# A change to a kernel

A Trainium2 kernel in raw Bass. Each change is traced through the code before it is run; then its result is given, and at the end why.

## The inputs

From the reference program:

~~~python
kernel_name = 'mk_decoder_preln_d4_seqx_r8_9e159d'
~~~

The reference program's inputs, by name, type and shape:

~~~text
x: float32 [8, 256, 128]
ctx_1024: float32 [8, 64, 128]
mask_1xSxS2_if1: int32 [1, 256, 64]
L0_attn_Wq: float32 [128, 128]
L0_attn_Wk: float32 [128, 128]
L0_attn_Wv: float32 [128, 128]
L0_attn_Wo: float32 [128, 128]
L0_attn_norm_w: float32 [16]
L0_xattn_Wq: float32 [128, 128]
L0_xattn_bq: float32 [128]
L0_xattn_Wk: float32 [128, 128]
L0_xattn_bk: float32 [128]
L0_xattn_Wv: float32 [128, 128]
L0_xattn_bv: float32 [128]
L0_xattn_Wo: float32 [128, 128]
L0_xattn_bo: float32 [128]
L0_ffn_weight: float32 [128, 128]
L0_ffn_bias: float32 [128]
L1_attn_W_kv: float32 [128, 32]
L1_attn_g_kv: float32 [32]
L1_attn_W_kdec: float32 [32, 128]
L1_attn_W_vdec: float32 [32, 128]
L1_attn_W_q: float32 [128, 64]
L1_attn_W_qdec: float32 [64, 128]
L1_attn_W_krope: float32 [128, 512]
L1_attn_W_qrope: float32 [64, 512]
L1_attn_W_o: float32 [128, 128]
L1_ffn_centroids: float32 [16, 128]
L1_ffn_expert_biases: float32 [16]
L1_ffn_Wr: float32 [16, 128, 128]
L1_ffn_br: float32 [16, 128]
L1_ffn_Ws: float32 [2, 128, 128]
L1_ffn_bs: float32 [2, 128]
L2_attn_q_proj_weight: float32 [128, 128]
L2_attn_k_proj_weight: float32 [128, 128]
L2_attn_v_proj_weight: float32 [128, 128]
L2_attn_o_proj_weight: float32 [128, 128]
L2_xattn_Wq: float32 [128, 128]
L2_xattn_bq: float32 [128]
L2_xattn_Wk: float32 [128, 128]
L2_xattn_bk: float32 [128]
L2_xattn_Wv: float32 [128, 128]
L2_xattn_bv: float32 [128]
L2_xattn_Wo: float32 [128, 128]
L2_xattn_bo: float32 [128]
L2_ffn_router_w: float32 [64, 128]
L2_ffn_e_bias: float32 [64]
L2_ffn_gate_w: float32 [64, 128, 64]
L2_ffn_up_w: float32 [64, 128, 64]
L2_ffn_down_w: float32 [64, 64, 128]
L2_ffn_sh_gate_w: float32 [128, 256]
L2_ffn_sh_up_w: float32 [128, 256]
L2_ffn_sh_down_w: float32 [256, 128]
L3_attn_wq: float32 [128, 128]
L3_attn_wk: float32 [128, 128]
L3_attn_wv: float32 [128, 128]
L3_attn_wo: float32 [128, 128]
L3_attn_norm1_w: float32 [128]
L3_attn_norm2_w: float32 [128]
L3_attn_w1: float32 [512, 128]
L3_attn_w2: float32 [128, 512]
L3_attn_w3: float32 [512, 128]
L3_xattn_Wq: float32 [128, 128]
L3_xattn_bq: float32 [128]
L3_xattn_Aq: float32 [16, 128]
L3_xattn_Bq: float32 [128, 16]
L3_xattn_Wf: float32 [256, 128]
L3_xattn_bf: float32 [256]
L3_xattn_Af: float32 [16, 128]
L3_xattn_Bf: float32 [256, 16]
L3_xattn_Wp: float32 [128, 128]
L3_xattn_bp: float32 [128]
L3_xattn_Ap: float32 [16, 128]
L3_xattn_Bp: float32 [128, 16]
L3_ffn_Wr: float32 [8, 128]
L3_ffn_W1: float32 [8, 512, 128]
L3_ffn_b1: float32 [8, 512]
L3_ffn_W2: float32 [8, 128, 512]
L3_ffn_b2: float32 [8, 128]
~~~

## The kernel

This version passes the check below. Parts that the changes do not touch are left out, as marked.

~~~python
from contextlib import ExitStack, contextmanager
import numpy as np
# ... lines 3 to 8 stand in the diff
ACT = mybir.ActivationFunctionType
X = mybir.AxisListType.X
ds = bass.ds
P = 128
B = 8
S = 256
T = S // P
TILES = B * T
C = 64
NEG = -1.0e30
LN_EPS = 1e-5
class Steps:
    def __init__(self, eng, sem, turn, per_turn):
        self.eng, self.sem, self.turn, self.per_turn, self.n = eng, sem, turn, per_turn, 0
    def done(self, instruction):
        instruction.then_inc(self.sem, 1)
        self.n += 1
    def settle(self):
        self.eng.wait_ge(self.sem, self.turn * self.per_turn + self.n)
    def close(self):
        assert self.n == self.per_turn, (self.n, self.per_turn)
@contextmanager
def layer(nc, name):
    with ExitStack() as own:
        sems = []
        def sem(what):
            sems.append(own.enter_context(nc.semaphore(f"{name}_{what}")))
            return sems[-1]
        def sb(what, shape, dtype=F32):
            return own.enter_context(nc.sbuf_tensor(f"{name}_{what}", shape, dtype))
# ... lines 39 to 50 left out
    for _ in range(3):
# ... lines 52 to 59 left out
    own = Steps(dve, sem, 0, NORM_STEPS)
# ... lines 61 to 88 left out
def linear_attention(nc, net):
    H, D, G = 8, 16, 2
    J = H // G
    w = net.weights["L0_attn"]
    ident, tril_kq = net.ident, net.tril_kq
    ps = net.psum
    with layer(nc, "l0a") as (sem, sb):
        h = sb("h", [P, T, P])
        h_ready, norm_step = sem("h_ready"), sem("norm_step")
        hT = sb("hT", [P, S])
# ... lines 99 to 128 left out
            def _(pool):
                pool.memset(qT[:], 0.0).then_inc(cleared, 1)
                pool.memset(v1[:], 0.0).then_inc(cleared, 1)
                pool.wait_ge(cleared, 2)
                pool.memset(v1[:, :, :, D:D + 1], 1.0).then_inc(cleared, 1)
# ... lines 134 to 245 left out
    def turn(b, behind=True, ahead=True):
        for lead, step in steps:
# ... lines 248 to 250 left out
    for lead, step in steps:
        if lead > 0:
            step(0)
    turn(0, behind=False)
# ... lines 255 to 257 left out
    for lead, step in steps:
        if lead < 0:
            step(B - 1)
def is_first(b):
    return isinstance(b, int) and b == 0
# ... lines 263 to 276 left out
        self.net, self.w = net, net.weights[name]
# ... lines 278 to 280 left out
        self.hT = sb("hT", [P, S])
# ... lines 282 to 292 left out
        self.step, self.tok_ready = sem("prep_step"), sem("tok_ready")
        self.per_turn = 4 + (T + 3 if self.rope else 0)
# ... lines 295 to 322 left out
        own = Steps(dve, self.step, b, self.per_turn)
# ... lines 324 to 362 left out
def self_attention(nc, net, name, Projections, finish, finish_steps, before=None):
    w = net.weights[name]
    ident, ident_bf = net.ident, net.ident_bf
    ps = net.psum
# ... lines 367 to 384 left out
        tok_psum, operands = sem("tok_psum"), sem("operands")
# ... lines 386 to 399 left out
        def chunk(i):
            per = wide
            n, part = i // per, i % per
            pairs = PAIRS // per
            return n, part * pairs, pairs
# ... lines 405 to 505 left out
                def rows_turn(b):
                    pe.wait_ge(oT_ready, b + 1)
                    for t in range(T):
                        for g in range(4):
                            last = pe.transpose(oTT_ps[:, t, g * P:(g + 1) * P], oT[:, g, t * P:(t + 1) * P], ident)
                    last.then_inc(oTT_psum, 1)
# ... lines 512 to 579 left out
                def rows_turn(b):
                    dve.wait_ge(oTT_psum, b + 1)
                    ov = oTT_ps.rearrange("p t (h e) -> p (t h) e", e=32)
                    dve.reciprocal(rden[:], ov[:, :, D8:D8 + 1]).then_inc(inverted, 1)
                    dve.wait_ge(inverted, b + 1)
                    dve.tensor_tensor(o[:], ov[:, :, 0:D8], rden[:].to_broadcast([P, T * H16, D8]), ALU.mult).then_inc(on_ready, 1)
# ... lines 586 to 604 left out
def cross_attention(nc, net, name):
# ... lines 606 to 608 left out
    R = 16
    ident, ident_bf = net.ident, net.ident_bf
    ps = net.psum
    with layer(nc, name) as (sem, sb):
        norm_step, cleared = sem("norm_step"), sem("cleared")
        h, hT = sb("h", [P, T, P]), sb("hT", [P, S])
        low = sb("low", [R, B * C])
# ... lines 616 to 645 left out
        with nc.Block() as block:
# ... lines 647 to 670 left out
            def _(pe):
# ... lines 672 to 738 left out
                def rows_turn(b):
                    pe.wait_ge(oT_ready, b + 1)
                    for t in range(T):
                        for a in range(2):
                            last = pe.transpose(oTT_ps[:, (2 * t + a) * P:(2 * t + a + 1) * P], oT[:, a, t * P:(t + 1) * P], ident)
                    last.then_inc(oTT_psum, 1)
# ... lines 745 to 803 left out
            def _(dve):
# ... lines 805 to 812 left out
                def score_turn(b):
                    for t in range(T):
                        dve.wait_ge(s1_psum, T * b + t + 1)
                        dve.tensor_reduce(nmax[:, t, :], slot(t).rearrange("p a (h c) -> p (a h) c", c=C), X, ALU.max,
                                          negate=True).then_inc(s1_read, 1)
                    dve.wait_ge(s1_read, T * (b + 1))
                    split_maxima(dve, b, nmax, nrest, mparts, m_step, m_ready)
                def rows_turn(b):
                    dve.wait_ge(oTT_psum, b + 1)
                    ov = oTT_ps.rearrange("p (g e) -> p g e", e=32)
                    dve.reciprocal(rden[:], ov[:, :, 2 * D8:2 * D8 + 2]).then_inc(inverted, 1)
                    dve.wait_ge(inverted, b + 1)
                    dve.tensor_tensor(o[:], ov[:, :, 0:2 * D8].rearrange("p g (j d) -> p g j d", j=2),
                                      rden[:].unsqueeze(3).to_broadcast([P, T * PAIRS, 2, D8]), ALU.mult).then_inc(on_ready, 1)
# ... lines 827 to 834 left out
def l3_cross(nc, net):
# ... lines 836 to 849 stand in the diff
        self.found = sb("found", [P, T, 8])
        self.left = sb("left", [P, T, E + 8])
        self.taken = sb("taken", [P, T, E])
        self.weights = sb("weights", [P, T, E])
        if groups:
            self.best = sb("best", [P, T, groups, 8])
            self.gseen, self.gleft = sb("gseen", [P, T, groups + 8]), sb("gleft", [P, T, groups + 8])
# ... lines 857 to 869 stand in the diff
    def constants(self, pool):
        pool.memset(self.seen[:], -BIG).then_inc(self.set_up, 1)
        pool.memset(self.found[:], -BIG).then_inc(self.set_up, 1)
        if self.groups:
            pool.memset(self.gseen[:], -BIG).then_inc(self.set_up, 1)
# ... lines 875 to 897 stand in the diff
            own.settle()
            own.done(dve.tensor_tensor(self.gseen[:, :, 0:self.groups], self.best[:, :, :, 0], self.best[:, :, :, 1], ALU.add))
# ... lines 900 to 905 left out
            own.done(dve.tensor_tensor(grouped, grouped, self.open[:].unsqueeze(3).to_broadcast([P, T, self.groups, width]), ALU.mult))
            own.settle()
# ... lines 908 to 930 stand in the diff
            own.settle()
            own.done(dve.tensor_scalar(self.total[:], self.total[:], self.normed, None, ALU.add))
# ... lines 933 to 935 left out
            dve.tensor_tensor(self.weights[:], self.weights[:], self.total[:].unsqueeze(2).to_broadcast([P, T, E]),
                              ALU.mult).then_inc(self.routed, 1)
        else:
            dve.sem_inc(self.routed, 1)
        self.steps = own.n
# ... lines 941 to 952 stand in the diff
    ident = net.ident
    per_group = {"gated": 2, "gelu": 1, "linear": 1}[kind]
    N_GROUPS = E // per_group
    unit = {"gated": 3 * P, "gelu": 2 * P, "linear": P}[kind]
    y_ps = ps[:, 0:CHUNKS, :].rearrange("p a c -> p (a c)")
# ... lines 958 to 964 stand in the diff
            router = Router(name, w, E, take, groups, normed, sem, sb)
        norm_step, h_ready, hT_psum, hT_ready, all_ready = (
            sem("norm_step"), sem("h_ready"), sem("hT_psum"), sem("hT_ready"), sem("all_ready"))
        wT_psum, wT_ready, w_stored = sem("wT_psum"), sem("wT_ready"), sem("w_stored")
        hT_ps, logits_ps, wT_ps = ps[:, 0, 0:S], ps[:, 1, 0:T * E], ps[0:max(E, 1), 2, 0:S]
        logits = logits_ps.rearrange("p (t e) -> p t e", t=T) if E else None
        with nc.Block() as block:
            if E:
                @block.sync
                def _(sp):
                    sp.wait_ge(wT_ready, B)
                    sp.dma_start(net.scratch[0:E, :], wT[:]).then_inc(w_stored, 16)
                    sp.wait_ge(w_stored, 16)
            @block.gpsimd
# ... lines 979 to 991 stand in the diff
                        last = pe.transpose(hT_ps[:, t * P:(t + 1) * P], h[:, t, :], ident)
# ... lines 993 to 1015 stand in the diff
                if rows:
                    rows.scales(dve, norm_step)
                else:
# ... lines 1019 to 1055 stand in the diff
                def _(sp):
                    def load(group, k):
                        sp.dma_start(wt[k][:].unsqueeze(1), net.expert_dram[name][:, ds(group, 1), :]).then_inc(wt_loaded[k], 16)
                        for j in range(per_group):
                            part = P // per_group
                            sp.dma_start(spread[k][j * part:(j + 1) * part, :],
                                         net.scratch[ds(group * per_group + j, 1), :].partition_broadcast(part)
# ... lines 1063 to 1089 stand in the diff
                if kind == "linear":
# ... lines 1091 to 1216 stand in the diff
        tail_steps = RESIDUAL_STEPS + (1 if rows else 0)
        with nc.Block() as block:
            @block.tensor
            def _(pe):
                with pe.Fori(0, B) as b:
                    pe.wait_ge(yT_ready, b + 1)
                    pe.wait_ge(tail_step, tail_steps * b)
                    for t in range(T):
                        last = pe.transpose(rows_ps[:, t * P:(t + 1) * P], yT[:, t * P:(t + 1) * P], ident)
                    last.then_inc(y_psum, 1)
            @block.scalar
            def _(act):
                with act.Fori(0, B) as b:
                    act.wait_ge(y_psum, b)
                    if kind == "linear":
                        act.activation(yT[:], y_ps[:, ds(b * S, S)], ACT.Identity, bias=shared_bias[:]).then_inc(yT_ready, 1)
                    else:
                        act.copy(yT[:], y_ps[:, ds(b * S, S)]).then_inc(yT_ready, 1)
# ... lines 1235 to 1251 left out
def whole_cross(nc, net, name):
# ... lines 1253 to 1255 left out
    ident = net.ident
    ps = net.psum
    with layer(nc, name) as (sem, sb):
        norm_step = sem("norm_step")
        h, hT = sb("h", [P, T, P]), sb("hT", [P, S])
# ... lines 1261 to 1266 left out
        nmax, total = sb("nmax", [P, T]), sb("total", [P, T])
# ... lines 1268 to 1277 left out
        pT_ps, o_ps, y_ps = ps[0:C, 3, 0:S], ps[:, 4, 0:S], ps[:, 5, 0:T * P]
        last_use = o_psum if projected else y_psum
        with nc.Block() as block:
            @block.gpsimd
            def _(pool):
                if projected:
                    pool.wait_ge(v_ready, B)
                with pool.Fori(0, B) as b:
                    pool.wait_ge(last_use, b)
                    pool.tensor_copy(vb[:].unsqueeze(1), v[:, ds(b, 1), :]).then_inc(vb_ready, 1)
            @block.tensor
            def _(pe):
# ... lines 1290 to 1303 left out
                def query_turn(b):
                    if projected:
                        pe.wait_ge(hT_ready, b + 1)
                        pe.matmul(q_ps, w["Wq"], hT[:], start=True, stop=True).then_inc(q_psum, 1)
                def score_turn(b):
                    pe.wait_ge(q_ready if projected else hT_ready, b + 1)
                    for t in range(T):
                        last = pe.matmul(s_ps[:, t * C:(t + 1) * C], qT[:, t * P:(t + 1) * P], kT[:, ds(b * C, C)], start=True, stop=True)
                    last.then_inc(s_psum, 1)
# ... lines 1313 to 1319 stand in the diff
                    pe.wait_ge(vb_ready, b + 1)
                    pe.wait_ge(tail_step, tail_steps * b)
# ... lines 1322 to 1361 left out
            def _(dve):
# ... lines 1363 to 1375 left out
                def score_turn(b):
                    own = Steps(dve, s_step, b, 2)
                    dve.wait_ge(s_psum, b + 1)
                    scores = s_ps.rearrange("p (t c) -> p t c", t=T)
# ... lines 1380 to 1419 left out
def quantised_linear(nc, net):
    w = net.weights["L0_ffn"]
    ps = net.psum
    FP8_MAX = 448.0
    RMAX = bass.bass_isa.ReduceOp.max
    with layer(nc, "L0_ffn") as (sem, sb):
# ... lines 1426 to 1435 left out
        norm_step, h_ready, max_step, scale_step, amax_ready, all_ready = (
# ... lines 1437 to 1442 left out
            def _(pool):
                pool.wait_ge(amax_ready, 2)
                pool.partition_all_reduce(amax_all[:], amax[:], P, RMAX).then_inc(all_ready, 1)
# ... lines 1446 to 1457 left out
            def _(act):
                with act.Fori(0, B) as b:
                    act.wait_ge(hqT_psum, b + 1)
                    act.copy(hqT[:], hqT_ps).then_inc(hqT_ready, 1)
# ... lines 1462 to 1500 left out
class LowRankProjections:
    dtype = F32
    expands = 1
    Q_RANK, KV_RANK, ROPE = 64, 32, 32
# ... lines 1505 to 1508 left out
    def __init__(self, net, name, sem, sb, ps):
        self.net, self.w, self.ps = net, net.weights[name], ps
        R = self.Q_RANK + self.KV_RANK
        self.R = R
        self.h, self.hT, self.cT = sb("h", [P, T, P]), sb("hT", [P, S]), sb("cT", [P, S])
# ... lines 1514 to 1523 left out
        self.v_psum, self.v_ready, self.step = sem("v_psum"), sem("v_ready"), sem("prep_step")
# ... lines 1525 to 1578 left out
        own = Steps(dve, self.step, b, 4 + ROOT_STEPS)
# ... lines 1580 to 1623 left out
        net = self.net
        own = Steps(dve, sem, 0, 4 + ROOT_STEPS)
# ... lines 1626 to 1656 left out
        self.net, self.w = net, net.weights["L3_attn_ffn"]
    def scales(self, dve, sem):
        net = self.net
        own = Steps(dve, sem, 0, 8 + ROOT_STEPS)
# ... lines 1661 to 1693 left out
def prologue(nc, net, held):
    def keep(name, shape, dtype):
        return held.enter_context(nc.sbuf_tensor(name, shape, dtype))
    net.ident_bf = keep("ident_bf", [P, P], BF16)[:]
    net.late_keys, net.early_queries = keep("late_keys", [P, 4 * P], BF16), keep("early_queries", [P, 4 * P], BF16)
    net.late_context, net.early_rows = keep("late_context", [P, 8 * C], BF16), keep("early_rows", [P, 2 * C], BF16)
    net.of_head, net.of_pair = keep("of_head", [P, 16, P], BF16), keep("of_pair", [P, 8, P], BF16)
    net.ctx = keep("ctx", [P, B * C // P, P], F32)
    net.ctx_rows = keep("ctx_rows", [C, B, P], F32)
    net.ctxT = keep("ctxT", [P, B * C], F32)
    net.ctxT2 = keep("ctxT2", [P, B, 2 * C], F32)
    net.low2 = keep("low2", [16, B, 2 * C], F32)
    consts = net.weights["consts"]
    net.head_rows = consts["head_rows"]
# ... lines 1708 to 1711 left out
            def _(sp):
                sp.dma_start(net.ctx[:], net.ctx_dram.rearrange("(n p) d -> p n d", p=P)).then_inc(ctx_loaded, 16)
                sp.dma_start(net.ctx_rows[:], net.ctx_dram.rearrange("(b c) d -> c b d", c=C)).then_inc(ctx_loaded, 16)
# ... lines 1715 to 1717 left out
                pool.tensor_copy(net.ident_bf, consts["ident"]).then_inc(made, 1)
# ... lines 1719 to 1727 left out
            def _(pe):
                pe.wait_ge(net.loaded["consts"], 16)
                pe.wait_ge(ctx_loaded, 32)
                for n in range(B * C // P):
                    last = pe.transpose(net.psum[:, 0, n * P:(n + 1) * P], net.ctx[:, n, :], net.ident)
                last.then_inc(ctx_psum, 1)
            @block.scalar
            def _(act):
                act.wait_ge(ctx_psum, 1)
                act.copy(net.ctxT[:], net.psum[:, 0, :]).then_inc(ctx_ready, 1)
                act.wait_ge(ctx_ready, 1)
                for j in range(2):
                    act.copy(net.ctxT2[:, :, j * C:(j + 1) * C], net.ctxT[:].rearrange("p (b c) -> p b c", c=C)).then_inc(ctx_ready, 1)
            @block.vector
            def _(dve):
                dve.wait_ge(net.loaded["x"], 32)
                with dve.Fori(0, TILES) as n:
                    dve.bn_stats(net.stats[:, ds(n, 1), :], net.x[:, ds(n, 1), :]).then_inc(moments, 1)
def program(nc, inputs, fields, out, names=tuple(LAYERS)):
    with ExitStack() as held:
        class net:
            pass
        net.psum = held.enter_context(nc.psum_tensor("psum", [P, 8, 512], F32))
        net.x = held.enter_context(nc.sbuf_tensor("x", [P, TILES, P], F32))
        net.loaded = {}
        net.stats = held.enter_context(nc.sbuf_tensor("stats", [P, TILES, 6], F32))
        net.mean, net.var, net.rstd, net.norm_a, net.norm_b, net.norm_c, net.root2 = (
            held.enter_context(nc.sbuf_tensor(name, [P, TILES], F32))
            for name in ("mean", "var", "rstd", "norm_a", "norm_b", "norm_c", "root2"))
        net.y = held.enter_context(nc.sbuf_tensor("y", [P, TILES, P], F32))
        net.mask = held.enter_context(nc.sbuf_tensor("mask", [P, T, C], I32))
        net.loaded["mask"] = held.enter_context(nc.semaphore("loaded_mask"))
        nc.sync.dma_start(net.mask[:], inputs["mask"].rearrange("(t p) c -> p t c", p=P)).then_inc(net.loaded["mask"], 16)
        net.weights = {}
        packs = [n for n in fields if n == "consts" or {"L3_attn_ffn": "L3_attn"}.get(n, n) in names]
        tiles = {}
# ... lines 1764 to 1770 left out
        net.ident = net.weights["consts"]["ident"]
        net.tril_kq = net.weights["consts"]["tril_kq"]
        net.ctx_dram = inputs["ctx"]
        net.expert_dram = {n: inputs[f"{n}_experts"] for n in names if f"{n}_experts" in inputs}
        net.scratch = nc.dram_tensor("scratch", (64, B * S), F32, kind="Internal").ap()
# ... lines 1776 to 1786 left out
    spread = np.zeros((w.shape[0], heads, slot), w.dtype)
# ... lines 1788 to 1882 left out
        E, D, H = a["L2_ffn_gate_w"].shape
        up = [a[f"L2_ffn_{n}_w"].reshape(E // 2, 2, D, H).transpose(2, 0, 1, 3).reshape(D, E // 2, 2 * H) for n in ("gate", "up")]
        down = a["L2_ffn_down_w"].reshape(E // 2, 2 * H, D).transpose(1, 0, 2)
        return np.concatenate(up + [down], axis=2)
    if name == "L3_ffn":
        E, M, D = a["L3_ffn_W1"].shape
        up = a["L3_ffn_W1"].reshape(E, M // P, P, D).transpose(3, 0, 1, 2)
        down = a["L3_ffn_W2"].reshape(E, D, M // P, P).transpose(3, 0, 2, 1)
# ... lines 1891 to 1897 left out
    arrays, fields = {"x": a["x"].reshape(B * S, P), "ctx": a["ctx_1024"].reshape(B * C, P),
                      "mask": a["mask_1xSxS2_if1"].reshape(S, C)}, {}
# ... lines 1900 to 1902 left out
        at, fields[pack], columns = 0, {}, []
# ... lines 1904 to 1915 left out
    inputs = {n: nc.dram_tensor(f"in_{n}", v.shape, mybir.dt.from_np(v.dtype), kind="ExternalInput").ap() for n, v in arrays.items()}
# ... lines 1917 to 1923 left out
~~~

## The check

Each version is built for the chip and then run in the instruction-level simulator with its race detector on. The run must end, and the outputs must be finite and agree with the reference within bounds. A version can fail by a data race, a semaphore race, a deadlock, NaN or inf, wrong values, a read of memory that it has not written, or a refusal by the build. The simulator fills memory that was never written with NaN and refuses most reads of bytes that still belong to an earlier tile.

## Change 1, to the kernel above

~~~diff
--- before.py
+++ after.py
@@ -3,6 +3,7 @@
 import concourse.bass as bass
 from concourse import mybir
 F32 = mybir.dt.float32
+F32R = mybir.dt.float32r
 BF16 = mybir.dt.bfloat16
 I32 = mybir.dt.int32
 ALU = mybir.AluOpType
@@ -836,14 +837,18 @@
     cross_attention(nc, net, "L3_xattn")
 CHUNK = 512
 CHUNKS = B * S // CHUNK
+LAG = 2
+SPLIT_AT = 2
 BIG = 3.0e38
 class Router:
     def __init__(self, name, w, E, take, groups, normed, sem, sb):
         self.w, self.E, self.take, self.groups, self.normed = w, E, take, groups, normed
         self.bias = w["rbias"] if "rbias" in w else None
-        self.shift = sb("shift", [P, T])
-        self.raw = sb("raw", [P, T, E])
-        self.scores = sb("scores", [P, T, E])
+        self.mark = sb("mark", [P, 1])
+        self.shift = sb("shift", [P, TILES])
+        self.raw = sb("raw", [P, TILES, E])
+        self.scores = sb("scores", [P, TILES, E])
+        self.totals = sb("totals", [P, TILES])
         self.total = sb("total", [P, T])
         self.seen = sb("seen", [P, T, E + 8])
         self.top = sb("top", [P, T, 8])
@@ -857,13 +862,14 @@
             self.open = sb("open", [P, T, groups])
             self.shut = sb("shut", [P, T, groups])
         self.step, self.set_up = sem("router_step"), sem("router_set_up")
-        self.logits_psum, self.shifted, self.scored, self.routed = (
-            sem("logits_psum"), sem("shifted"), sem("scored"), sem("routed"))
+        self.logits_psum, self.raw_ready, self.shifted, self.scored, self.routed = (
+            sem("logits_psum"), sem("raw_ready"), sem("shifted"), sem("scored"), sem("routed"))
+        self.logits_read = self.scored if groups else self.raw_ready
         per = 2 * T + (take < 8) + 2
         if groups:
             per += 1 + T * groups + 1 + (2 * T + 1) + 4
         else:
-            per += 3
+            per += 2
         if normed is not None:
             per += 3
         self.per_turn = per
@@ -875,23 +881,38 @@
         self.n_constants = 3 if self.groups else 2
     def take_first(self, own, seen, left, n, width):
         dve = own.eng
+        dve.tensor_copy(self.mark[:], self.found[:, 0, 0:1])
         for t in range(T):
             own.done(dve.max(self.top[:, t, :], seen[:, t, 0:width]))
         own.settle()
         if n < 8:
             own.done(dve.tensor_copy(self.found[:, :, 0:n], self.top[:, :, 0:n]))
             own.settle()
+        dve.tensor_copy(self.mark[:], self.seen[:, 0, 0:1])
         for t in range(T):
             own.done(dve.match_replace(left[:, t, :], (self.found if n < 8 else self.top)[:, t, :], seen[:, t, :], BIG))
         own.settle()
-    def vector(self, dve, b, logits):
+    def shifts(self, dve, b, logits):
+        if self.groups:
+            return
+        dve.wait_ge(self.logits_psum, b + 1)
+        raw = self.raw[:, ds(b * T, T), :]
+        if self.bias is not None:
+            dve.tensor_tensor(raw, logits, self.bias.unsqueeze(1).to_broadcast([P, T, self.E]), ALU.add).then_inc(self.raw_ready, 1)
+        else:
+            dve.tensor_copy(raw, logits).then_inc(self.raw_ready, 1)
+        dve.wait_ge(self.raw_ready, b + 1)
+        dve.tensor_reduce(self.shift[:, ds(b * T, T)], raw, X, ALU.max, negate=True).then_inc(self.shifted, 1)
+    def vector(self, dve, b):
         own = Steps(dve, self.step, b, self.per_turn)
         E, seen = self.E, self.seen[:, :, 0:self.E]
+        scores = self.scores[:, ds(b * T, T), :]
         if self.groups:
             dve.wait_ge(self.scored, b + 1)
-            own.done(dve.tensor_tensor(seen, self.scores[:], self.bias.unsqueeze(1).to_broadcast([P, T, E]), ALU.add))
+            own.done(dve.tensor_tensor(seen, scores, self.bias.unsqueeze(1).to_broadcast([P, T, E]), ALU.add))
             own.settle()
             width = E // self.groups
+            dve.tensor_copy(self.mark[:], self.seen[:, 0, 0:1])
             for t in range(T):
                 for g in range(self.groups):
                     own.done(dve.max(self.best[:, t, g, :], self.seen[:, t, g * width:(g + 1) * width]))
@@ -908,23 +929,15 @@
             own.done(dve.tensor_tensor(grouped, grouped, self.shut[:].unsqueeze(3).to_broadcast([P, T, self.groups, width]), ALU.add))
             own.settle()
         else:
-            dve.wait_ge(self.logits_psum, b + 1)
-            if self.bias is not None:
-                own.done(dve.tensor_tensor(self.raw[:], logits, self.bias.unsqueeze(1).to_broadcast([P, T, E]), ALU.add))
-                own.settle()
-            else:
-                own.done(dve.tensor_copy(self.raw[:], logits))
-                own.settle()
-            dve.tensor_reduce(self.shift[:], self.raw[:], X, ALU.max, negate=True).then_inc(self.shifted, 1)
             dve.wait_ge(self.scored, T * (b + 1))
-            own.done(dve.reciprocal(self.total[:], self.total[:]))
+            own.done(dve.reciprocal(self.total[:], self.totals[:, ds(b * T, T)]))
             own.settle()
-            own.done(dve.tensor_tensor(seen, self.scores[:], self.total[:].unsqueeze(2).to_broadcast([P, T, E]), ALU.mult))
+            own.done(dve.tensor_tensor(seen, scores, self.total[:].unsqueeze(2).to_broadcast([P, T, E]), ALU.mult))
             own.settle()
         self.take_first(own, self.seen[:], self.left[:], self.take, E)
         own.done(dve.tensor_scalar(self.taken[:], self.left[:, :, 0:E], BIG / 2, None, ALU.is_ge))
         own.settle()
-        own.done(dve.tensor_tensor(self.weights[:], self.taken[:], self.scores[:] if self.groups else seen, ALU.mult))
+        own.done(dve.tensor_tensor(self.weights[:], self.taken[:], scores if self.groups else seen, ALU.mult))
         own.settle()
         if self.normed is not None:
             own.done(dve.tensor_reduce(self.total[:], self.weights[:], X, ALU.add))
@@ -941,12 +954,13 @@
     def scalar(self, act, b, logits):
         if self.groups:
             act.wait_ge(self.logits_psum, b + 1)
-            act.activation(self.scores[:], logits, ACT.Sigmoid).then_inc(self.scored, 1)
+            act.activation(self.scores[:, ds(b * T, T), :], logits, ACT.Sigmoid).then_inc(self.scored, 1)
         else:
             act.wait_ge(self.shifted, b + 1)
             for t in range(T):
-                act.activation(self.scores[:, t, :], self.raw[:, t, :], ACT.Exp, bias=self.shift[:, t:t + 1],
-                               accum_out=self.total[:, t:t + 1]).then_inc(self.scored, 1)
+                n = ds(b * T + t, 1)
+                act.activation(self.scores[:, n, :], self.raw[:, n, :], ACT.Exp, bias=self.shift[:, n],
+                               accum_out=self.totals[:, n]).then_inc(self.scored, 1)
 def mixture(nc, net, name, E=0, take=0, groups=0, normed=None, M=1, kind="gated", shared=0, rows=None):
     w = net.weights[name]
     ps = net.psum
@@ -958,7 +972,14 @@
     def chunk(c):
         return slice(c * CHUNK, (c + 1) * CHUNK)
     with layer(nc, name) as (sem, sb):
-        hT_all = sb("hT_all", [P, B * S])
+        split = kind != "linear"
+        if split:
+            hT_high, hT_low = sb("hT_high", [P, B * S], F32R), sb("hT_low", [P, B * S], F32R)
+            if shared:
+                shared_high, shared_low = (sb(f"shared_{n}", [P, shared * unit], F32R) for n in ("high", "low"))
+        else:
+            hT_all = sb("hT_all", [P, B * S])
+        shared_split, high_ready = sem("shared_split"), sem("high_ready")
         h, hT = sb("h", [P, T, P]), sb("hT", [P, S])
         if E:
             wT = sb("wT", [E, B * S])
@@ -979,13 +1000,23 @@
             def _(pool):
                 if E:
                     router.constants(pool)
+                if shared and split:
+                    pool.wait_ge(net.loaded[name], 16)
+                    pool.tensor_copy(shared_high[:], w["shared"]).then_inc(shared_split, 1)
+                    pool.wait_ge(shared_split, 1)
+                    pool.tensor_tensor(shared_low[:], w["shared"], shared_high[:], ALU.subtract).then_inc(shared_split, 1)
                 with pool.Fori(0, B) as b:
                     pool.wait_ge(hT_ready, b + 1)
-                    pool.tensor_copy(hT_all[:, ds(b * S, S)], hT[:]).then_inc(all_ready, 1)
+                    if split:
+                        pool.tensor_copy(hT_high[:, ds(b * S, S)], hT[:]).then_inc(high_ready, 1)
+                        pool.wait_ge(high_ready, b + 1)
+                        pool.tensor_tensor(hT_low[:, ds(b * S, S)], hT[:], hT_high[:, ds(b * S, S)], ALU.subtract).then_inc(all_ready, 1)
+                    else:
+                        pool.tensor_copy(hT_all[:, ds(b * S, S)], hT[:]).then_inc(all_ready, 1)
             @block.tensor
             def _(pe):
                 pe.wait_ge(net.loaded[name], 16)
-                with pe.Fori(0, B) as b:
+                def rows_turn(b):
                     pe.wait_ge(h_ready, T * (b + 1))
                     pe.wait_ge(hT_ready, b)
                     for t in range(T):
@@ -993,23 +1024,30 @@
                     last.then_inc(hT_psum, 1)
                     if E:
                         pe.wait_ge(hT_ready, b + 1)
+                        pe.wait_ge(router.logits_read, b)
                         for t in range(T):
                             last = pe.matmul(logits_ps[:, t * E:(t + 1) * E], hT[:, t * P:(t + 1) * P], w["router"], start=True, stop=True)
                         last.then_inc(router.logits_psum, 1)
-                        pe.wait_ge(router.routed, b + 1)
-                        for t in range(T):
-                            last = pe.transpose(wT_ps[:, t * P:(t + 1) * P], router.weights[:, t, :], ident)
-                        last.then_inc(wT_psum, 1)
+                def weights_turn(b):
+                    pe.wait_ge(router.routed, b + 1)
+                    for t in range(T):
+                        last = pe.matmul(wT_ps[:, t * P:(t + 1) * P], router.weights[:, t, :], ident, start=True, stop=True)
+                    last.then_inc(wT_psum, 1)
+                in_turn(pe, [(1, rows_turn)] + [(0, weights_turn)] * bool(E))
             @block.scalar
             def _(act):
-                with act.Fori(0, B) as b:
+                def rows_turn(b):
                     act.wait_ge(hT_psum, b + 1)
                     act.wait_ge(all_ready, b)
+                    if E:
+                        act.wait_ge(router.logits_psum, b)
                     act.copy(hT[:], hT_ps).then_inc(hT_ready, 1)
                     if E:
                         router.scalar(act, b, logits)
-                        act.wait_ge(wT_psum, b + 1)
-                        act.copy(wT[:, ds(b * S, S)], wT_ps).then_inc(wT_ready, 1)
+                def weights_turn(b):
+                    act.wait_ge(wT_psum, b + 1)
+                    act.copy(wT[:, ds(b * S, S)], wT_ps).then_inc(wT_ready, 1)
+                in_turn(act, [(1, rows_turn)] + [(0, weights_turn)] * bool(E))
             @block.vector
             def _(dve):
                 dve.wait_ge(net.loaded[name], 16)
@@ -1019,37 +1057,61 @@
                     norm_scales(dve, net, norm_step)
                 if E:
                     dve.wait_ge(router.set_up, 3 if groups else 2)
-                with dve.Fori(0, B) as b:
+                def rows_turn(b):
                     dve.wait_ge(hT_psum, b)
                     if rows:
                         rows.rows(dve, b, h, h_ready)
                     else:
                         normalise(dve, net, b, h, h_ready)
                     if E:
-                        router.vector(dve, b, logits)
-                        assert router.steps == router.per_turn, (router.steps, router.per_turn)
-        wt = [sb(f"wt{k}", [P, M * unit + (M if kind == "gelu" else 0)]) for k in range(2)] if E else []
+                        router.shifts(dve, b, logits)
+                def weights_turn(b):
+                    router.vector(dve, b)
+                    assert router.steps == router.per_turn, (router.steps, router.per_turn)
+                in_turn(dve, [(1, rows_turn)] + [(0, weights_turn)] * bool(E))
+        biases = M if kind == "gelu" else 0
+        wt = [sb(f"wt{k}", [P, M * unit + biases]) for k in range(2)] if E else []
+        wt_high = [sb(f"wt_high{k}", [P, M * unit], F32R) for k in range(2)] if E and split else []
+        wt_low = [sb(f"wt_low{k}", [P, M * unit], F32R) for k in range(2)] if E and split else []
         spread = [sb(f"spread{k}", [P, B * S]) for k in range(2)] if E else []
-        gate = sb("gate", [P, 2, CHUNK])
-        act_out = sb("act_out", [P, 2, CHUNK])
-        hidden = sb("hidden", [P, 2, CHUNK])
+        gate = sb("gate", [P, CHUNKS, CHUNK])
+        act_out = sb("act_out", [P, CHUNKS, CHUNK])
+        hidden = sb("hidden", [P, CHUNKS, CHUNK])
+        if split:
+            hid_high, hid_low = sb("hid_high", [P, CHUNKS, CHUNK], F32R), sb("hid_low", [P, CHUNKS, CHUNK], F32R)
         wt_loaded = [sem(f"wt_loaded{k}") for k in range(2)]
+        wt_split = [sem(f"wt_split{k}") for k in range(2)]
         spread_loaded = [sem(f"spread_loaded{k}") for k in range(2)]
-        up_psum, gate_ready, act_ready, hidden_ready, down_done = (
-            sem("up_psum"), sem("gate_ready"), sem("act_ready"), sem("hidden_ready"), sem("down_done"))
+        up_psum, gate_ready, act_ready, hidden_ready, hid_high_ready, hid_low_ready, down_done = (
+            sem("up_psum"), sem("gate_ready"), sem("act_ready"), sem("hidden_ready"), sem("hid_high_ready"),
+            sem("hid_low_ready"), sem("down_done"))
         halves = sem("halves")
         shared_bias = sb("shared_bias", [P, 1])
         fixed = shared * CHUNKS
-        turn = 2 * M * CHUNKS
+        group_steps = M * CHUNKS
+        turn = 2 * group_steps
+        TURNS = N_GROUPS // 2
         gated = kind == "gated"
-        def two_back(s, n):
-            return s - 1 if fixed or n else s
-        def fields(k, m):
-            at = m * unit
-            return [wt[k][:, at + i * P:at + (i + 1) * P] for i in range(unit // P)]
+        operands_there = hid_low_ready if split else hidden_ready
+        n_parts = unit // P
+        def fields(tiles, m):
+            return [[t[:, (m * n_parts + i) * P:(m * n_parts + i + 1) * P] for t in tiles] for i in range(n_parts)]
+        def expert_fields(k, m):
+            return fields((wt_high[k], wt_low[k]) if split else (wt[k],), m)
         def shared_fields(m):
-            at = m * unit
-            return [w["shared"][:, at + i * P:at + (i + 1) * P] for i in range(unit // P)]
+            return fields((shared_high, shared_low) if split else (w["shared"],), m)
+        def product(pe, out, left, right, start, stop):
+            if len(left) == 1:
+                return pe.matmul(out, left[0], right[0], start=start, stop=stop, skip_group_check=True)
+            pe.matmul(out, left[0], right[0], start=start, stop=False, skip_group_check=True)
+            pe.matmul(out, left[1], right[0], start=False, stop=False, skip_group_check=True)
+            return pe.matmul(out, left[0], right[1], start=False, stop=stop, skip_group_check=True)
+        def turns(body):
+            body(0, True, False)
+            if TURNS > 2:
+                with body.eng.Fori(1, TURNS - 1) as i:
+                    body(i, False, False)
+            body(TURNS - 1, False, True)
         with nc.Block() as block:
             if E:
                 @block.sync
@@ -1063,27 +1125,34 @@
                                          ).then_inc(spread_loaded[k], 16)
                     for k in range(2):
                         load(k, k)
-                    with sp.Fori(0, N_GROUPS // 2 - 1) as i:
+                    with sp.Fori(0, TURNS - 1) as i:
                         for k in range(2):
-                            sp.wait_ge(down_done, fixed + i * turn + (k + 1) * M * CHUNKS)
+                            sp.wait_ge(hidden_ready, fixed + i * turn + (k + 1) * group_steps)
+                            if split:
+                                sp.wait_ge(wt_split[k], 2 * (i + 1))
+                            else:
+                                sp.wait_ge(down_done, fixed + i * turn + (k + 1) * group_steps)
                             load(2 * i + 2 + k, k)
             @block.tensor
             def _(pe):
                 pe.wait_ge(net.loaded[name], 16)
-                def up(s, operands, c):
+                if split and shared:
+                    pe.wait_ge(shared_split, 2)
+                inputs = [hT_high, hT_low] if split else [hT_all]
+                hiddens = [hid_high, hid_low] if split else [hidden]
+                def up(s, operands, c, wait):
                     if kind == "linear":
                         return
-                    if s is not None:
-                        pe.wait_ge(act_ready, s)
-                    p = c % 2
-                    last = pe.matmul(ps[:, 4 + p, :], operands[0], hT_all[:, chunk(c)], start=True, stop=True)
+                    if wait:
+                        pe.wait_ge(act_ready, s - 1)
+                    rows_in = [t[:, chunk(c)] for t in inputs]
+                    last = product(pe, ps[:, 4 + c % 2, :], operands[0], rows_in, True, True)
                     if gated:
-                        last = pe.matmul(ps[:, 6 + p, :], operands[1], hT_all[:, chunk(c)], start=True, stop=True)
+                        last = product(pe, ps[:, 6 + c % 2, :], operands[1], rows_in, True, True)
                     last.then_inc(up_psum, 1)
                 def down(s, operands, c, start, stop):
-                    pe.wait_ge(hidden_ready, s)
-                    pe.matmul(ps[:, c, :], operands[-1], hidden[:, c % 2, :], start=start, stop=stop,
-                              skip_group_check=True).then_inc(down_done, 1)
+                    pe.wait_ge(operands_there, s + 1)
+                    product(pe, ps[:, c, :], operands[-1], [t[:, c, :] for t in hiddens], start, stop).then_inc(down_done, 1)
                 if "ybias" in w:
                     for c in range(CHUNKS):
                         pe.matmul(ps[:, c, :], w["ybias"], wT[:, chunk(c)], start=True, stop=False, skip_group_check=True)
@@ -1091,126 +1160,153 @@
                     for c in range(CHUNKS):
                         pe.matmul(ps[:, c, :], ident, hT_all[:, chunk(c)], start=False, stop=False, skip_group_check=True)
                 started = "ybias" in w
-                n = 0
-                waiting = None
+                late = []
                 for m in range(shared):
                     for c in range(CHUNKS):
-                        up(n - 1 if n >= 2 else None, shared_fields(m), c)
-                        if waiting:
-                            down(*waiting)
-                        waiting = (n + 1, shared_fields(m), c, not started and m == 0, not E and m == shared - 1)
+                        n = m * CHUNKS + c
+                        up(n, shared_fields(m), c, n >= 2)
+                        late.append((n, shared_fields(m), c, not started and m == 0, not E and m == shared - 1))
+                        if len(late) > LAG:
+                            down(*late.pop(0))
+                if E:
+                    def body(i, first, last):
+                        s = fixed + i * turn
+                        if not first:
+                            late[:] = [(s - LAG + j, expert_fields(1, M - 1), CHUNKS - LAG + j, False, False) for j in range(LAG)]
+                        n = 0
+                        for k in range(2):
+                            if split:
+                                pe.wait_ge(wt_split[k], 2 * (i + 1))
+                            else:
+                                pe.wait_ge(wt_loaded[k], 16 * (i + 1))
+                            for m in range(M):
+                                for c in range(CHUNKS):
+                                    up(s + n, expert_fields(k, m), c, fixed or not first or n >= 2)
+                                    late.append((s + n, expert_fields(k, m), c, False, last and k == 1 and m == M - 1))
+                                    if len(late) > LAG:
+                                        down(*late.pop(0))
+                                    n += 1
+                    body.eng = pe
+                    turns(body)
+                for step in late:
+                    down(*step)
+            def all_steps(eng, step, loaded=(), split_next=None, close=None):
+                n = 0
+                if split_next:
+                    split_next(0, 0)
+                for m in range(shared):
+                    for c in range(CHUNKS):
+                        step(n, c, None, m, n)
                         n += 1
                 if E:
-                    def turn_steps(i, first):
-                        late = waiting if first else None
-                        s = fixed + i * turn
-                        before = (s, fields(1, M - 1), CHUNKS - 1, False, False)
-                        if late is None and not first:
-                            late = before
-                        n = 0
-                        for k in range(2):
-                            pe.wait_ge(wt_loaded[k], 16 * (i + 1))
-                            for m in range(M):
-                                for c in range(CHUNKS):
-                                    at = s + n
-                                    up(at - 1 if (fixed or not first or n >= 2) else None, fields(k, m), c)
-                                    if late:
-                                        down(*late)
-                                    late = (at + 1, fields(k, m), c, False, False)
-                                    n += 1
-                    turn_steps(0, True)
-                    with pe.Fori(1, N_GROUPS // 2) as i:
-                        turn_steps(i, False)
-                    s = fixed + N_GROUPS // 2 * turn
-                    down(s, fields(1, M - 1), CHUNKS - 1, False, True)
-                else:
-                    down(*waiting)
-            def all_steps(eng, step, loaded=()):
-                n = 0
-                for m in range(shared):
-                    for c in range(CHUNKS):
-                        step(n, n, None, m, c)
-                        n += 1
-                if E:
-                    with eng.Fori(0, N_GROUPS // 2) as i:
+                    def body(i, first, last):
                         n = 0
                         for k in range(2):
                             for sems, per in loaded:
                                 eng.wait_ge(sems[k], per * (i + 1))
                             for m in range(M):
                                 for c in range(CHUNKS):
-                                    step(fixed + i * turn + n, n, k, m, c)
+                                    step(fixed + i * turn + n, c, k, m, fixed + n if first else 4)
+                                    if split_next and m == M - 1 and c == SPLIT_AT and not (last and k == 1):
+                                        split_next(i + k, 1 - k)
                                     n += 1
+                    body.eng = eng
+                    turns(body)
+                if close:
+                    close(fixed + TURNS * turn if E else fixed)
+            def high_split(eng, copy):
+                def split_next(i, k):
+                    eng.wait_ge(wt_loaded[k], 16 * (i + 1))
+                    if not (is_first(i) and k == 0):
+                        eng.wait_ge(down_done, fixed + (i * 2 + k - 1) * group_steps)
+                    copy(wt_high[k][:], wt[k][:, 0:M * unit]).then_inc(wt_split[k], 1)
+                return split_next
+            def low_split(eng):
+                def split_next(i, k):
+                    eng.wait_ge(wt_split[k], 2 * i + 1)
+                    eng.tensor_tensor(wt_low[k][:], wt[k][:, 0:M * unit], wt_high[k][:], ALU.subtract).then_inc(wt_split[k], 1)
+                return split_next
             spread_there = ((spread_loaded, 16 * per_group),)
             @block.scalar
             def _(act):
-                def gated_step(s, n, k, m, c):
-                    p = c % 2
+                def high(s, c):
+                    act.wait_ge(hidden_ready, s + 1)
+                    act.copy(hid_high[:, c, :], hidden[:, c, :]).then_inc(hid_high_ready, 1)
+                def gated_step(s, c, k, m, n):
                     act.wait_ge(up_psum, s + 1)
-                    if k is not None or n >= 2:
-                        act.wait_ge(act_ready, s - 1)
-                    act.activation(gate[:, p, :], ps[:, 4 + p, :], ACT.Silu).then_inc(gate_ready, 1)
-                def gelu_step(s, n, k, m, c):
-                    p = c % 2
+                    act.activation(gate[:, c, :], ps[:, 4 + c % 2, :], ACT.Silu).then_inc(gate_ready, 1)
+                    if n >= 1:
+                        high(s - 1, (c - 1) % CHUNKS)
+                def gelu_step(s, c, k, m, n):
                     act.wait_ge(up_psum, s + 1)
-                    act.wait_ge(hidden_ready, two_back(s, n))
-                    act.activation(act_out[:, p, :], ps[:, 4 + p, :], ACT.Gelu,
+                    act.activation(act_out[:, c, :], ps[:, 4 + c % 2, :], ACT.Gelu,
                                    bias=wt[k][:, M * unit + m:M * unit + m + 1]).then_inc(act_ready, 1)
-                if gated:
-                    all_steps(act, gated_step)
-                elif kind == "gelu":
-                    all_steps(act, gelu_step, ((wt_loaded, 16),))
+                    if n >= 1:
+                        high(s - 1, (c - 1) % CHUNKS)
+                def close(s):
+                    high(s - 1, CHUNKS - 1)
+                if split:
+                    all_steps(act, gated_step if gated else gelu_step, (), high_split(act, act.copy) if E else None, close)
             @block.vector
             def _(dve):
-                def gated_step(s, n, k, m, c):
-                    p = c % 2
+                def low(s, c):
+                    dve.wait_ge(hid_high_ready, s + 1)
+                    dve.tensor_tensor(hid_low[:, c, :], hidden[:, c, :], hid_high[:, c, :], ALU.subtract).then_inc(hid_low_ready, 1)
+                def gated_step(s, c, k, m, n):
                     dve.wait_ge(gate_ready, s + 1)
                     if k is None:
-                        if n >= 2:
-                            dve.wait_ge(down_done, s - 1)
-                        dve.tensor_tensor(hidden[:, p, :], gate[:, p, :], ps[:, 6 + p, :], ALU.mult).then_inc(act_ready, 1)
+                        dve.tensor_tensor(hidden[:, c, :], gate[:, c, :], ps[:, 6 + c % 2, :], ALU.mult).then_inc(act_ready, 1)
                         dve.wait_ge(act_ready, s + 1)
                         dve.sem_inc(hidden_ready, 1)
                     else:
-                        dve.wait_ge(hidden_ready, s - 1)
-                        dve.tensor_tensor(act_out[:, p, :], gate[:, p, :], ps[:, 6 + p, :], ALU.mult).then_inc(act_ready, 1)
-                def gelu_step(s, n, k, m, c):
-                    p = c % 2
+                        dve.tensor_tensor(act_out[:, c, :], gate[:, c, :], ps[:, 6 + c % 2, :], ALU.mult).then_inc(act_ready, 1)
+                    if n >= 1:
+                        low(s - 1, (c - 1) % CHUNKS)
+                def close(s):
+                    low(s - 1, CHUNKS - 1)
+                def gelu_step(s, c, k, m, n):
                     dve.wait_ge(act_ready, s + 1)
-                    dve.wait_ge(down_done, two_back(s, n))
-                    dve.tensor_tensor(hidden[:, p, :], act_out[:, p, :], spread[k][:, chunk(c)], ALU.mult).then_inc(hidden_ready, 1)
-                def linear_step(s, n, k, m, c):
-                    p = c % 2
-                    if k is not None or n >= 2:
-                        dve.wait_ge(down_done, s - 1)
+                    dve.tensor_tensor(hidden[:, c, :], act_out[:, c, :], spread[k][:, chunk(c)], ALU.mult).then_inc(hidden_ready, 1)
+                def linear_step(s, c, k, m, n):
+                    if n >= 4:
+                        dve.wait_ge(down_done, s - 3)
                     if k is None:
-                        dve.tensor_scalar(hidden[:, p, :], hT_all[:, chunk(c)], 1.0 / shared, None, ALU.mult).then_inc(hidden_ready, 1)
+                        dve.tensor_scalar(hidden[:, c, :], hT_all[:, chunk(c)], 1.0 / shared, None, ALU.mult).then_inc(hidden_ready, 1)
                     else:
-                        dve.tensor_tensor(hidden[:, p, :], hT_all[:, chunk(c)], spread[k][:, chunk(c)], ALU.mult).then_inc(hidden_ready, 1)
+                        dve.tensor_tensor(hidden[:, c, :], hT_all[:, chunk(c)], spread[k][:, chunk(c)], ALU.mult).then_inc(hidden_ready, 1)
                 if kind == "linear":
                     dve.tensor_tensor(shared_bias[:], w["bs"][:, 0:1], w["bs"][:, 1:2], ALU.add).then_inc(halves, 1)
                     dve.wait_ge(halves, 1)
                     dve.tensor_scalar(shared_bias[:], shared_bias[:], 1.0 / shared, None, ALU.mult).then_inc(halves, 1)
                 if gated:
-                    all_steps(dve, gated_step)
+                    all_steps(dve, gated_step, (), low_split(dve) if E else None, close)
                 elif kind == "gelu":
-                    all_steps(dve, gelu_step, spread_there)
+                    all_steps(dve, gelu_step, spread_there, low_split(dve))
                 else:
                     all_steps(dve, linear_step, spread_there)
-            if gated and E:
-                @block.gpsimd
-                def _(pool):
-                    with pool.Fori(0, N_GROUPS // 2) as i:
+            @block.gpsimd
+            def _(pool):
+                if gated and E:
+                    pool.wait_ge(act_ready, fixed)
+                    def body(i, first, last):
                         n = 0
                         for k in range(2):
                             pool.wait_ge(spread_loaded[k], 16 * per_group * (i + 1))
                             for m in range(M):
                                 for c in range(CHUNKS):
-                                    s = fixed + i * turn + n
-                                    pool.wait_ge(act_ready, s + 1)
-                                    pool.wait_ge(down_done, s - 1)
-                                    pool.tensor_tensor(hidden[:, c % 2, :], act_out[:, c % 2, :], spread[k][:, chunk(c)], ALU.mult).then_inc(hidden_ready, 1)
+                                    pool.wait_ge(act_ready, fixed + i * turn + n + 1)
+                                    pool.tensor_tensor(hidden[:, c, :], act_out[:, c, :], spread[k][:, chunk(c)], ALU.mult).then_inc(hidden_ready, 1)
                                     n += 1
+                    body.eng = pool
+                    turns(body)
+                if kind == "gelu":
+                    def body(i, first, last):
+                        for n in range(turn):
+                            c = n % CHUNKS
+                            pool.wait_ge(hid_high_ready, fixed + i * turn + n + 1)
+                            pool.tensor_tensor(hid_low[:, c, :], hidden[:, c, :], hid_high[:, c, :], ALU.subtract).then_inc(hid_low_ready, 1)
+                    body.eng = pool
+                    turns(body)
         yT = sb("yT", [P, S])
         yT_ready, y_psum, tail_step = sem("yT_ready"), sem("y_psum"), sem("tail_step")
         rows_ps = ps[:, 4, 0:S]
@@ -1313,7 +1409,7 @@
                 def probs_turn(b):
                     pe.wait_ge(p_normed, b + 1)
                     for t in range(T):
-                        last = pe.transpose(pT_ps[:, t * P:(t + 1) * P], p[:, t, :], ident)
+                        last = pe.matmul(pT_ps[:, t * P:(t + 1) * P], p[:, t, :], ident, start=True, stop=True)
                     last.then_inc(pT_psum, 1)
                 def output_turn(b):
                     pe.wait_ge(pT_ready, b + 1)
~~~

### Trace

1. Hunks in order.
- Header: F32R is added.
- Router: `LAG`, `SPLIT_AT` and `mark` are added. `shift`, `raw` and `scores` grow to TILES slots and `totals` is new with TILES slots, while `total`, `weights`, `seen` and `left` keep T. `raw_ready` and `logits_read` are new. `shifts` is separated from `vector`, and ACT indexes by tile.
- `mixture` buffers: `hT_high`/`hT_low`, and `shared_high`/`shared_low`, in F32R. Pool does the splitting.
- First block: PE, ACT and DVE loops become `in_turn` with `(1, rows_turn)` and `(0, weights_turn)`. Banks are 0 (`hT_ps`), 1 (`logits_ps`) and 2 (`wT_ps`).
- Expert block: four-slot `gate`, `act_out`, `hidden`, `hid_high`, `hid_low`; `wt_high`/`wt_low`; `wt_split`; down lags by 2; banks 0 to 3 and 4 to 7.
- `whole_cross`: the transpose becomes a matmul by `ident`.

2. `Router` counts. For no groups, `per` falls by one because the raw step left `own`, so 3 becomes 2 (reciprocal, multiply). The `mark` copies are not counted, and they read only `found` or `seen` after a settle or a set-up wait. The count holds.

3. Does bank 1 get overwritten early? PE rows(b) runs `pe.wait_ge(router.logits_read, b)`. Without groups `raw_ready` gains one per turn, and with groups `scored` gains one per turn. Closed.

4. `hT`: ACT rows(b) waits `all_ready >= b`, which follows both Pool reads, and `logits_psum >= b`, which follows the PE reads. `hT_ps`: PE waits `hT_ready >= b`. `h`: DVE waits `hT_psum >= b`. All three close.

5. Stream orders under `in_turn`. The printed prologue runs the positive lead on 0, then `turn(0, behind=False)`. Some of its lines are left out, but leads 1 and 0 give, on each engine, rows(0), rows(1), weights(0), rows(2), weights(1), ..., rows(7), weights(6), weights(7).

6. Is `wT_ps` (bank 2) free when PE weights(b) writes it? The reader is ACT `act.copy(wT[:, ds(b * S, S)], wT_ps)` of turn b-1. PE weights(b) waits only `routed >= b + 1`. For b=1, PE rows(2) came before it and waited `hT_ready >= 3`. ACT gives that in rows(2), after its weights(0) copy in the same strict FIFO. For b=6, rows(7) waits `hT_ready >= 8`, given after the copy of turn 5. These are covered.

7. The last trip, b=7, has no rows(8). PE weights(7) waits `routed >= 8`. That comes from DVE weights(7), which waits `scored` (16 without groups, 8 with). ACT raised that in rows(7), before weights(6). The copy of turn 6 therefore follows everything that `routed = 8` depends on. PE never waits `wT_ready`. The write of bank 2 for turn 7 and the ACT read for turn 6 have no ordering path. The Trainium skill's PSUM page also says that two engines on one bank and quadrant at once are a collision, which the hardware does not arbitrate.

8. Is `router.weights` free when DVE overwrites it? It has T slots, the same bytes every turn. The reader is PE `pe.matmul(wT_ps[...], router.weights[:, t, :], ident, ...)` in weights(b-1). With no groups and b=1, DVE rows(2) calls `shifts`, which waits `logits_psum >= 3`. PE gives that in rows(2), after weights(0). Covered in the middle turns.

9. With groups, `shifts` returns at once. For b=1, DVE rows(2) waits `hT_psum >= 2`, which PE rows(1) gave before weights(0). `vector(1)` waits `scored >= 2`, from ACT rows(1), fed by PE rows(1). Neither covers PE weights(0). The DVE write of turn 1 and the PE read of turn 0 are unordered, and the same holds each later turn.

10. Without groups at b=7, DVE has no rows(8). Its newest knowledge of PE is `logits_psum >= 8`, from PE rows(7), before PE weights(6). DVE weights(7) then overwrites the bytes PE weights(6) reads, again with no path. Lines 933 to 935 inside the normalisation are left out. They come after the `weights` write already made in `take_first`'s aftermath, so they cannot protect it.

11. The removed loop had this order. DVE `vector(b)` waited `logits_psum` or `scored` of turn b, produced after PE's transposes of turn b-1. The PE transposes of turn b followed `hT_ready >= b + 1`, after the ACT copy of turn b-1. The skewed order moved those waits a turn too early.

12. Expert block slots. At step s PE has issued down(s-3) before up(s). down(s-3) waits `hid_low_ready >= s-2`. So `up_psum >= s+1` covers hidden, `hid_high`, `hid_low` and `act_out` of s-4. `gate` slot s-4 is covered by up(s) waiting `act_ready >= s-1`. Banks 4 to 7 alternate by c % 2 and the same wait covers s-2. Closed.

13. `wt_split` deadlock question, M=1. At step s0+2, ACT waits `down_done` for the whole previous group. PE issues down(s0-1) after up(s0+1), needing `hid_low_ready >= s0`, made by high(s0-1) and low(s0-1) around step s0. No cycle. The reload waits `wt_split[k] >= 2(i+1)`, so both splits have read `wt`. The gelu bias is covered by `hidden_ready`.

14. PE's `late` is rebuilt as s-2, s-1 with chunks 2, 3, and the stop flag falls only in the last turn. Linear: `down_done >= s - 3` frees the slot of s-4. At a group's start PE holds two late downs, yet the reload it waits for needs only the group two back. No hang.

15. Numerics: high×high, low×high and high×low are summed and low×low is dropped, which is small. Operands reach PE as written F32R tiles. The `whole_cross` matmul writes bank 3 with start and stop, and left times identity gives the transpose. The SBUF total cannot be formed, since the weight packs are not printed.

16. Ranking: the earliest fault is the unordered rewrite of `router.weights` against PE's read (each turn with groups, the last turn without). Next is bank 2 at the last turn. Both are missing happens-before edges rather than wrong numbers in likely timing. A race detector that follows semaphore order should report a data race. The remaining doubt is a detector that sees only real overlap in time.

Verdict before the run: it fails with a data race (chance of passing: 23 in 100).

### Result

The version failed with a data race.

~~~text
RaceCondition: Single-core race (core 0)
WRITE(L1_ffn_weights) without proper synchronization with prior op READ(L1_ffn_weights) which is PE instruction #2122, but this WRITE is only synchronized with PE instructions through #2121.
Prior Instruction I-2895 :  PE Matmult wait:S[L1_ffn_routed]>=R[PE_tmp_2885] out=[dt.float32@psum_set+1024:[[4096, 16], [1, 128]]] in=[dt.float32@w_consts_set:[[673, 128], [1, 128]], dt.float32@L1_ffn_weights_set:[[32, 128], [1, 16]]] start_tensor_calc=True stop_tensor_calc=True tile_size=(128, 32) tile_position=(0, 0)  layer=L1_ffn
Current Instruction I-3170 : DVE TensorTensor wait:S[L1_ffn_router_step]>=71 out=[dt.float32@L1_ffn_weights_set:[[32, 128], [1, 32]]] in=[dt.float32@L1_ffn_taken_set:[[32, 128], [1, 32]], dt.float32@L1_ffn_seen_set:[[48, 128], [24, 2], [1, 16]]] op=AluOpType.mult  update:S[L1_ffn_router_step]++1 layer=L1_ffn
~~~

## Trying a fix

Step 10 names this fault: at `S[L1_ffn_router_step]>=71`, 7·9+8, DVE turn 7 rewrites `L1_ffn_weights`, synchronized only through PE #2121, while #2122 of turn 6 reads it. A `wT_psum` wait closes it and step 9; a `wT_ready` wait closes step 7's bank 2.

~~~diff
--- before.py
+++ after.py
@@ -1031,4 +1031,5 @@
                 def weights_turn(b):
                     pe.wait_ge(router.routed, b + 1)
+                    pe.wait_ge(wT_ready, b)
                     for t in range(T):
                         last = pe.matmul(wT_ps[:, t * P:(t + 1) * P], router.weights[:, t, :], ident, start=True, stop=True)
@@ -1067,4 +1068,5 @@
                         router.shifts(dve, b, logits)
                 def weights_turn(b):
+                    dve.wait_ge(wT_psum, b)
                     router.vector(dve, b)
                     assert router.steps == router.per_turn, (router.steps, router.per_turn)
~~~

Each turn raises `wT_psum` and `wT_ready` once, so a count of b marks turn b-1 finished. Both producers precede the waiting step without needing it, so no cycle forms. `router_step` counts and space stay unchanged. The remaining risk is a fault in the expert block of L1 or in later layers, which the first report may have hidden; the slots and split waits recounted there close, so passing is likelier than not. Chance of passing: 77 in 100.

The patched version passed the check.

The run confirms that the check passes with both waits; the patched version was not run on a chip. Neither hunk ran alone, so the bank 2 wait, which no message showed to be needed, is not separately proven. The patch cures the reported race. Its DVE wait stands before all of `router.vector`, though for PE's read of `router.weights` only the `self.weights` multiply needs it: with groups, and in the last turn, overlap with PE's `weights_turn` is given up.

## Why change 1 failed

A write must be ordered after every earlier read of the same bytes; the race detector asks for that order. Before the change PE's one loop put turn b-1's transposes ahead of turn b's logits, so DVE's wait on turn b protected `router.weights`.

On a chip the engines run independently and meet only through semaphores, so the overwrite is possible. The intervening DVE steps leave slack, and whether it ever strikes is not run.

The trace in hindsight. The verdict was right, and step 10 decided it. Step 7's second fault, bank 2 rewritten by PE weights(7) while ACT may still read turn 6, stands in the failing version; the patched version lacks it, through `pe.wait_ge(wT_ready, b)`. No message shows that fault or step 9's grouped case; both follow from the printed lines, but step 9 also takes it that the left-out lines 900 to 905 and the unprinted `normalise` or `rows.rows` hold no further wait that orders PE's read. The `wT_psum` wait covers step 9. Step 10 set the left-out lines aside soundly, since they follow the write. Step 5 relied on a partly printed `in_turn`; the message's split of PE instructions agrees with it. The closing doubt, whether the detector needs real overlap, settles: it reports the missing ordering. One sentence of step 7 says too much: the copy of turn 6 follows ACT's part of what `routed = 8` depends on, but it is not ordered after DVE's own steps of turn 7. The fault needs only that `routed = 8` does not wait for that copy.

To carry over. When a loop is skewed so that one stage runs a turn ahead, check for each reused buffer that the next write is ordered after the last read, by a direct wait or by a chain of waits and queue order. Trace the last turn separately, because a stage that carried the ordering indirectly may no longer run there.
